# A change to a kernel

A Trainium2 kernel in Tile for eight cores. Each change is traced through the code before it is run; then its result is given, and at the end why.

## The inputs

From the reference program:

~~~python
kernel_name = 'mk_adj_preln_d4_adj_r2_0ffb12'
~~~

The reference program's inputs, by name, type and shape, before any split over the cores:

~~~text
x: bfloat16 [8, 2048, 128]
adj: bfloat16 [2048, 2048]
L0_gnn_W: bfloat16 [128, 128]
L1_gnn_W: bfloat16 [128, 128]
L1_gnn_a: bfloat16 [256, 1]
L2_gnn_Wg0: bfloat16 [128, 128]
L2_gnn_bg0: bfloat16 [128]
L2_gnn_Wg1: bfloat16 [128, 128]
L2_gnn_bg1: bfloat16 [128]
L2_gnn_Wih: bfloat16 [4, 512, 128]
L2_gnn_Whh: bfloat16 [4, 512, 128]
L2_gnn_bih: bfloat16 [4, 512]
L2_gnn_bhh: bfloat16 [4, 512]
L3_gnn_W1: bfloat16 [256, 128]
L3_gnn_b1: bfloat16 [256]
L3_gnn_g1: bfloat16 [256]
L3_gnn_be1: bfloat16 [256]
L3_gnn_W2: bfloat16 [128, 256]
L3_gnn_b2: bfloat16 [128]
L3_gnn_g2: bfloat16 [128]
L3_gnn_be2: bfloat16 [128]
~~~

## The kernel

This version passes the check below.

~~~python
import concourse.bass as bass
from concourse import masks, mybir
from concourse.libnrt import PhysicalAddress, get_dma_mask_from_physical, logical_to_physical_core_id
BF = mybir.dt.bfloat16
F32 = mybir.dt.float32
ALU = mybir.AluOpType
ACT = mybir.ActivationFunctionType
AX = mybir.AxisListType.X
GRP = [list(range(8))]
EPS = 1e-5
def input_shard_spec():
    return {"x": (("core_a", "core_b", "hbm"), None, None)}
def kernel(tc, ins, outs):
    nc = tc.nc
    V, S_, G_, PE, SY = nc.vector, nc.scalar, nc.gpsimd, nc.tensor, nc.sync
    out = outs[0]
    adj = ins["adj"]
    pid = nc.sync.partition_id()
    with (
        tc.sbuf_pool(name="const", bufs=1) as C,
        tc.sbuf_pool(name="work", bufs=1) as W,
        tc.psum_pool(name="ps", bufs=1) as PS,
    ):
        E1 = tc.sbuf_pool(name="early", bufs=1)
        X = E1.__enter__()
        class Ring:
            def __init__(self, banks):
                self.b, self.i = banks, 0
            def __call__(self, shape, dt, name="rb"):
                k = self.b[self.i % len(self.b)]
                self.i += 1
                return PS.tile(shape, dt, name=name, tag=f"b{k}")
        def bank(i, shape=(128, 512), dt=F32, name="bk"):
            return PS.tile(list(shape), dt, name=name, tag=f"b{i}")
        idn = C.tile([128, 128], BF, name="idn")
        masks.make_identity(nc, idn[:])
        ones = C.tile([128, 128], BF, name="ones")
        V.memset(ones[:], 1.0)
        zeros = C.tile([128, 512], BF, name="zeros")
        V.memset(zeros[:], 0.0)
        mhalf = C.tile([128, 16], F32, name="mhalf")
        V.memset(mhalf[:], -0.5)
        def zstart(ps_ap):
            PE.matmul(ps_ap, lhsT=zeros[:, 0:128], rhs=zeros[:, 0:ps_ap.shape[-1]], start=True, stop=False, skip_group_check=True)
        def after(a, b):
            tc.add_manual_dep(a.ins, b.ins.name, mybir.DependencyInfo(mybir.DependencyClass.NoSync, mybir.DependencyReason.DATA), reason="issue order")
        def throttle(a, b):
            tc.add_manual_dep(a.ins, b.ins.name, mybir.DependencyInfo(mybir.DependencyClass.Sync, mybir.DependencyReason.DATA), reason="few loads in flight")
        SM = X.tile([128, 16, 2048], BF, name="SM")
        AT = C.tile([128, 16, 2048], BF, name="AT")
        xin = X.tile([128, 16, 129], BF, name="xin", tag="xin")
        off = pid * 256
        asl, acol = [], []
        for t in range(2):
            a = X.tile([128, 2048], BF, name=f"asl{t}", tag="pt", bufs=2)
            SY.dma_start(out=a[:], in_=adj[bass.ds(off + t * 128, 128), :])
            asl.append(a)
        for t in range(2):
            a = X.tile([128, 8, 256], BF, name=f"acol{t}", tag="ptp", bufs=2)
            SY.dma_start(out=a[:], in_=adj[t * 1024:(t + 1) * 1024, bass.ds(off, 256)].rearrange("(t p) m -> p t m", p=128))
            acol.append(a)
        w0 = C.tile([128, 128], BF, name="w0")
        w1e = C.tile([128, 130], BF, name="w1e")
        wg0 = C.tile([128, 128], BF, name="wg0")
        wg1 = C.tile([128, 128], BF, name="wg1")
        l3w1 = W.tile([128, 2, 128], BF, name="l3w1")
        l3w2 = W.tile([128, 2, 128], BF, name="l3w2")
        rows = W.tile([64, 128], BF, name="rows")
        V.memset(rows[:], 0.0)
        bgr = C.tile([1, 2, 128], BF, name="bgr")
        bg0b = C.tile([128, 128], BF, name="bg0b")
        dgb = C.tile([128, 16, 1], BF, name="dgb")
        rowlist = [("L1_gnn_a", 2), ("L2_gnn_bg0", 1), ("L2_gnn_bg1", 1), ("L3_gnn_g1", 2), ("L3_gnn_be1", 2),
                   ("L3_gnn_g2", 1), ("L3_gnn_be2", 1), ("L2_gnn_bih", 16), ("L2_gnn_bhh", 16)]
        rpos, r = {}, 0
        small = [(w1e[:, 0:128], ins["L1_gnn_W"][:, :])]
        for nm, n in rowlist:
            src = ins[nm]
            src = src.rearrange("a b -> (a b)") if len(src.shape) == 2 else src[:]
            small.append((rows[r:r + n, :], src.rearrange("(r c) -> r c", c=128)))
            rpos[nm] = r
            r += n
        small += [
            (l3w1[:], ins["L3_gnn_W1"].rearrange("(b q) d -> q b d", q=128)),
            (l3w2[:], ins["L3_gnn_W2"].rearrange("q (b h) -> q b h", b=2)),
            (wg0[:], ins["L2_gnn_Wg0"][:, :]), (wg1[:], ins["L2_gnn_Wg1"][:, :]),
            (bg0b[:], ins["L2_gnn_bg0"][:].unsqueeze(0).to_broadcast([128, 128])),
            (bgr[:, 1, :], ins["L2_gnn_bg1"][:].unsqueeze(0)),
            (dgb[:], bass.AP(adj.tensor if hasattr(adj, "tensor") else adj, 0, [[2049, 128], [2049 * 128, 16], [1, 1]]))]
        S_.dma_start(out=xin[:, :, 0:128], in_=ins["x"][0].rearrange("(t p) f -> p t f", p=128))
        S_.dma_start(out=w0[:], in_=ins["L0_gnn_W"][:, :])
        fly = []
        for k in range(16):
            d = SY.dma_start(out=SM[:, k, :], in_=adj[k * 128:(k + 1) * 128, :])
            if 3 <= k < 9:
                throttle(d, fly[k - 3])
            fly.append(d)
            if k >= 8:
                for d, s in small[(k - 8) * 2:(k - 8) * 2 + 2]:
                    SY.dma_start(out=d, in_=s)
        for d, s in small[16:]:
            SY.dma_start(out=d, in_=s)
        tp = Ring([4, 5, 6, 7])
        dpk = W.tile([128, 2, 4], F32, name="dpk")
        for t in range(2):
            rj = W.tile([128, 2048], BF, name="rj", tag="h")
            S_.activation(rj[:], asl[t][:], ACT.Copy, accum_out=dpk[:, t, 2:3])
        pcs = bank(0, [128, 2], name="pcs")
        for t in range(2):
            for j in range(16):
                PE.matmul(pcs[:, t:t + 1], lhsT=acol[j // 8][:, j % 8, t * 128:(t + 1) * 128], rhs=ones[:, 0:1], start=(j == 0), stop=(j == 15), skip_group_check=True)
        V.tensor_copy(dpk[:, :, 3], pcs[:])
        for t in range(2):
            for hf in range(2):
                p = tp([128, 1024], BF)
                for j in range(8):
                    PE.transpose(p[:, j * 128:(j + 1) * 128], acol[hf][:, j, t * 128:(t + 1) * 128], idn[:])
                ssl = W.tile([128, 1024], BF, name="ssl", tag="zc", bufs=3)
                V.tensor_tensor(ssl[:], p[:], asl[t][:, hf * 1024:(hf + 1) * 1024], ALU.add)
                S_.activation(ssl[:], ssl[:], ACT.Relu, accum_out=dpk[:, t, hf:hf + 1])
        ds = W.tile([128, 2], F32, name="ds")
        e0 = W.tile([128, 2], F32, name="e0")
        pk = W.tile([128, 2, 3], F32, name="pk")
        V.tensor_copy(pk[:, :, 1:3], dpk[:, :, 2:4])
        V.tensor_tensor(ds[:], dpk[:, :, 0], dpk[:, :, 1], ALU.add)
        V.tensor_scalar(e0[:], ds[:], 0.0, 2.0, ALU.is_equal, ALU.mult)
        V.scalar_tensor_tensor(ds[:], ds[:], 1.0, e0[:], ALU.mult, ALU.add)
        V.tensor_scalar(ds[:], ds[:], 0.5, None, ALU.mult)
        G_.tensor_tensor(pk[:, :, 0], ds[:], mhalf[:, 0:2], ALU.pow)
        dd = W.tile([128, 16, 3], F32, name="dd")
        with tc.collective(replica_groups=GRP, shared_outs=[dd[:]], sems=1) as cc:
            (recv,) = cc.sems
            n = cc.remote_dma_broadcast_einops(dd[:].rearrange("p (r t) k -> p r (t k)", r=8), pk[:].rearrange("p t k -> p (t k)"), remote_sem=recv, repeat="R p f -> S p R f")
            got_dd = cc.wait_inc(recv, n, acquire=[dd[:]])
        q = C.tile([128, 16], F32, name="q")
        iq = C.tile([128, 16], F32, name="iq")
        nhq = C.tile([128, 16], F32, name="nhq")
        V.tensor_copy(q[:], dd[:, :, 0])
        V.reciprocal(iq[:], q[:])
        V.tensor_scalar(nhq[:], q[:], -0.5, None, ALU.mult)
        xt = C.tile([128, 16, 128], F32, name="xt")
        def ln_stats(src, ts, rs=None):
            nt = len(ts)
            st = W.tile([128, 4, 6], F32, name="st", tag="st", bufs=2)
            mv = W.tile([128, 4, 2], F32, name="mv", tag="mv", bufs=4)
            if rs is None:
                rs = W.tile([128, 4], F32, name="rs", tag="rs", bufs=4)
            for u, t in enumerate(ts):
                V.bn_stats(st[:, u, :], src[:, t, :])
                V.bn_aggr(mv[:, u, :], st[:, u, :])
            V.tensor_scalar(rs[:, 0:nt], mv[:, 0:nt, 1], EPS, None, ALU.add)
            G_.tensor_tensor(rs[:, 0:nt], rs[:, 0:nt], mhalf[:, 0:nt], ALU.pow)
            return mv, rs
        def ln_nb(mv, rs, nt):
            nb = W.tile([128, 4], F32, name="nb", tag="nb", bufs=4)
            V.tensor_scalar(nb[:, 0:nt], mv[:, 0:nt, 0], -1.0, None, ALU.mult)
            G_.tensor_tensor(nb[:, 0:nt], nb[:, 0:nt], rs[:, 0:nt], ALU.mult)
            return nb
        C4 = [list(range(c * 4, c * 4 + 4)) for c in range(4)]
        h = W.tile([128, 16, 128], BF, name="h", tag="h")
        hw = W.tile([128, 16, 129], BF, name="hw", tag="hb")
        rs0 = W.tile([128, 16], F32, name="rs0")
        xb = Ring([1, 2, 3])
        for c in range(4):
            mv, rs = ln_stats(xin[:, :, 0:128], C4[c], rs0[:, c * 4:c * 4 + 4])
            p = xb([128, 512], BF)
            for u, t in enumerate(C4[c]):
                V.tensor_scalar(h[:, t, :], xin[:, t, 0:128], mv[:, u, 0:1], 0.0, ALU.subtract, ALU.max)
                PE.transpose(p[:, u * 128:(u + 1) * 128], h[:, t, :], idn[:])
            hT = W.tile([128, 512], BF, name="hT", tag="zc", bufs=3)
            V.tensor_copy(hT[:], p[:])
            p = xb([128, 4, 128], F32)
            for u, t in enumerate(C4[c]):
                PE.matmul(p[:, u, :], lhsT=hT[:, u * 128:(u + 1) * 128], rhs=w0[:], start=True, stop=True)
            S_.activation(hw[:, c * 4:c * 4 + 4, 0:128], p[:], ACT.Copy)
        hq = W.tile([128, 16, 128], BF, name="hq", tag="h")
        hd = X.tile([128, 16, 128], BF, name="hd", tag="Gr")
        V.tensor_tensor(nhq[:], nhq[:], rs0[:], ALU.mult)
        V.tensor_tensor(iq[:], iq[:], rs0[:], ALU.mult)
        for t in range(16):
            V.tensor_scalar(hq[:, t, :], hw[:, t, 0:128], nhq[:, t:t + 1], None, ALU.mult)
        acc = [bank(i, name="acc") for i in range(4)]
        for c in range(4):
            zstart(acc[c][:])
        def r3(ap):
            return ap.rearrange("p (j c) -> p j c", c=128)
        def mask_step(k):
            kc = slice(k * 128, (k + 1) * 128)
            V.tensor_scalar(SM[:, 0:k + 1, kc], AT[:, 0:k + 1, kc], 0.0, None, ALU.not_equal)
            if k:
                V.tensor_scalar(SM[:, k, 0:k * 128], AT[:, k, 0:k * 128], 0.0, None, ALU.not_equal)
        cols = C.tile([128, 64], F32, name="cols")
        flag = C.tile([1, 1], mybir.dt.int32, name="flag")
        colsb = C.tile([128, 2], BF, name="colsb")
        w1T = C.tile([128, 256], BF, name="w1T")
        w2T = C.tile([128, 2, 128], BF, name="w2T")
        wT = W.tile([128, 128], BF, name="wT")
        lb = C.tile([128, 16], F32, name="lb")
        wa1 = W.tile([128, 1], F32, name="wa1")
        wa1b = C.tile([128, 128], BF, name="wa1b")
        def weight_prep():
            p = tp([128, 1024], BF)
            for j in range(2):
                PE.transpose(p[:, j * 128:(j + 1) * 128], l3w1[:, j, :], idn[:])
                PE.transpose(p[:, 256 + j * 128:256 + (j + 1) * 128], l3w2[:, j, :], idn[:])
            PE.transpose(p[:, 512:640], w1e[:, 0:128], idn[:])
            PE.transpose(p[:, 640:704], rows[:], idn[0:64, 0:64])
            V.tensor_copy(wT[:], p[:, 512:640])
            V.tensor_copy(cols[:], p[:, 640:704])
            V.tensor_copy(colsb[:], p[:, 640:642])
            V.tensor_copy(w1T[:], p[:, 0:256])
            V.tensor_copy(w2T[:], p[:, 256:512].rearrange("p (b c) -> p b c", b=2))
            a0, a1 = rpos["L2_gnn_bih"], rpos["L2_gnn_bhh"]
            V.tensor_tensor(lb[:], cols[:, a0:a0 + 16], cols[:, a1:a1 + 16], ALU.add)
            p = tp([128, 2], F32)
            PE.matmul(p[:], lhsT=wT[:], rhs=colsb[:], start=True, stop=True)
            V.tensor_copy(w1e[:, 128:129], p[:, 1:2])
            V.tensor_copy(w1e[:, 129:130], p[:, 0:1])
            V.tensor_copy(wa1[:], p[:, 0:1])
            V.tensor_scalar(wa1b[:], ones[:], wa1[:, 0:1], None, ALU.mult)
            wsq = W.tile([128, 2], BF, name="wsq")
            V.tensor_tensor(wsq[:], w1e[:, 128:130], w1e[:, 128:130], ALU.mult)
            p = tp([1, 2], F32)
            PE.matmul(p[:], lhsT=ones[:, 0:1], rhs=wsq[:], start=True, stop=True)
            fl = W.tile([1, 2], F32, name="fl")
            V.tensor_scalar(fl[:], p[:], 9.0, None, ALU.is_gt)
            V.tensor_tensor(flag[:], fl[:, 0:1], fl[:, 1:2], ALU.max)
        POOLK = (2, 3, 4, 5, 6, 7, 8, 9, 10, 11, 12, 13)
        def row_part(k):
            sv = SM[:, k, 0:k * 128]
            V.tensor_scalar(sv, sv, 0.0, None, ALU.max)
            for j in range(k):
                PE.matmul(acc[j // 4][:, (j % 4) * 128:(j % 4) * 128 + 128], lhsT=SM[:, k, j * 128:(j + 1) * 128], rhs=hq[:, k, :], start=False, stop=False, skip_group_check=True)
        for k in range(16):
            kc = slice(k * 128, (k + 1) * 128)
            for hf in range(2):
                p = tp([128, 1024], BF)
                for j in range(8):
                    jj = hf * 8 + j
                    PE.transpose(p[:, j * 128:(j + 1) * 128], SM[:, k, jj * 128:(jj + 1) * 128], idn[:])
                S_.activation(AT[:, hf * 8:hf * 8 + 8, kc], r3(p[:]), ACT.Copy)
                n = min(8, k + 1 - hf * 8)
                if n > 0:
                    sv = SM[:, hf * 8:hf * 8 + n, kc]
                    V.tensor_tensor(sv, r3(p[:, 0:n * 128]), sv, ALU.add)
                    V.tensor_scalar(sv, sv, 0.0, None, ALU.max)
            ak = acc[k // 4][:, (k % 4) * 128:(k % 4) * 128 + 128]
            if k:
                sv = SM[:, k, 0:k * 128]
                ti = (G_ if k in POOLK else V).tensor_tensor(sv, sv, AT[:, k, 0:k * 128], ALU.add)
                if k == POOLK[0]:
                    after(ti, got_dd)
            if k > 1:
                row_part(k - 1)
            for j in range(k + 1):
                PE.matmul(ak, lhsT=SM[:, j, kc], rhs=hq[:, j, :], start=False, stop=False, skip_group_check=True)
            if k == 15:
                row_part(15)
            if k >= 5:
                mask_step(k - 5)
            if 6 <= k < 10:
                c = k - 6
                for t in C4[c]:
                    S_.activation(hd[:, t, :], hw[:, t, 0:128], ACT.Copy, scale=iq[:, t:t + 1])
                PE.matmul(acc[c][:], lhsT=idn[:], rhs=hd[:, c * 4:c * 4 + 4, :], start=False, stop=False, skip_group_check=True)
            if k == 11:
                weight_prep()
        x2 = C.tile([128, 16, 128], F32, name="x2")
        h = W.tile([128, 16, 128], BF, name="h", tag="h")
        Gr = X.tile([128, 2048], BF, name="Gr", tag="Gr")
        JORD = [0, 1, 2, 3, 4, 5, 6, 7, 8, 9, 10, 11, 12, 13, 14, 15]
        ATILES = (1, 5, 9)
        PTILES = (2, 6, 10, 14)
        whf = X.tile([128, len(ATILES), 129], BF, name="whf")
        s12 = W.tile([128, 16, 2], F32, name="s12")
        E2 = W.tile([128, 16], F32, name="E2")
        T2 = W.tile([128, 16], F32, name="T2")
        NT2 = W.tile([128, 16], F32, name="NT2")
        F2 = W.tile([128, 16], F32, name="F2")
        tpb = Ring([4, 5, 6, 7])
        lnv = {}
        def stage_a(c):
            r0 = W.tile([128, 4, 128], BF, name="r0", tag="r0", bufs=2)
            for u in range(4):
                t = c * 4 + u
                S_.activation(r0[:, u, :], acc[c][:, u * 128:(u + 1) * 128], ACT.Relu, scale=q[:, t:t + 1])
            (V if c == 0 else G_).tensor_tensor(xt[:, c * 4:c * 4 + 4, :], xin[:, c * 4:c * 4 + 4, 0:128], r0[:], ALU.add)
            mv, rs = ln_stats(xt, C4[c])
            lnv[c] = (mv, rs, ln_nb(mv, rs, 4))
        def stage_b(c):
            mv, rs, nb = lnv[c]
            p = tpb([128, 512], BF)
            for u, t in enumerate(C4[c]):
                if u % 2:
                    V.tensor_scalar(h[:, t, :], xt[:, t, :], mv[:, u, 0:1], rs[:, u:u + 1], ALU.subtract, ALU.mult)
                else:
                    S_.activation(h[:, t, :], xt[:, t, :], ACT.Relu, scale=rs[:, u:u + 1], bias=nb[:, u:u + 1])
                PE.transpose(p[:, u * 128:(u + 1) * 128], h[:, t, :], idn[:])
            hT = W.tile([128, 512], BF, name="hT", tag="zc", bufs=3)
            V.tensor_scalar(hT[:], p[:], 0.0, None, ALU.max)
            p = tpb([128, 512], F32)
            PE.matmul(p[:], lhsT=wa1b[:], rhs=hT[:], start=True, stop=True)
            S_.activation(Gr[:, c * 512:(c + 1) * 512], p[:], ACT.Exp, scale=0.8)
            pw = []
            for v in range(2):
                p = tpb([128, 2, 256], F32)
                pw.append(p)
                cv = slice(c * 4 + v * 2, c * 4 + v * 2 + 2)
                for u in range(2):
                    w = v * 2 + u
                    PE.matmul(p[:, u, 0:130], lhsT=hT[:, w * 128:(w + 1) * 128], rhs=w1e[:], start=True, stop=True)
                S_.activation(E2[:, cv], p[:, :, 128], ACT.Exp)
                S_.activation(T2[:, cv], p[:, :, 128], ACT.Exp, scale=-0.8)
                S_.activation(F2[:, cv], p[:, :, 128], ACT.Exp, scale=0.2)
            c4 = slice(c * 4, c * 4 + 4)
            V.tensor_copy(whx[:, c4, 128], E2[:, c4])
            for v in range(2):
                t0 = c * 4 + v * 2
                V.tensor_tensor(whx[:, t0:t0 + 2, 0:128], pw[v][:, :, 0:128], E2[:, t0:t0 + 2].unsqueeze(2).to_broadcast([128, 2, 128]), ALU.mult)
                for u in range(2):
                    t = t0 + u
                    if t in ATILES:
                        i = ATILES.index(t)
                        S_.activation(whf[:, i, 0:128], pw[v][:, u, 0:128], ACT.Copy, scale=F2[:, t:t + 1])
                        V.tensor_copy(whf[:, i, 128:129], F2[:, t:t + 1])
                V.tensor_copy(s12[:, t0:t0 + 2, :], pw[v][:, :, 128:130])
            V.tensor_scalar(NT2[:, c4], T2[:, c4], -1.0, None, ALU.mult)
        stage_a(0)
        mask_step(11)
        stage_a(1)
        whx = W.tile([128, 16, 129], BF, name="whx", tag="hb")
        stage_b(0)
        stage_a(2)
        mask_step(12)
        stage_b(1)
        stage_a(3)
        mask_step(13)
        stage_b(2)
        mask_step(14)
        stage_b(3)
        mask_step(15)
        att = [bank(i, [128, 387], name="att") for i in range(6)]
        aview = [att[t // 3][:, (t % 3) * 129:(t % 3) * 129 + 129] for t in range(16)]
        for b in range(6):
            zstart(att[b][:])
        pts = {}
        def prep(j):
            kind = "a" if j in ATILES else "p" if j in PTILES else "d"
            pt = X.tile([128, 2048], BF, name="pt" + kind, tag={"a": "pta", "p": "ptp", "d": "pt"}[kind], bufs=2)
            if kind == "a":
                S_.activation(pt[:], Gr[:], ACT.Relu, bias=NT2[:, j:j + 1])
            else:
                V.tensor_scalar(pt[:], Gr[:], T2[:, j:j + 1], None, ALU.max)
            if kind == "p":
                G_.tensor_tensor(pt[:], pt[:], SM[:, j, :], ALU.mult)
            pts[j] = pt
        def finish_(j):
            pt = pts.pop(j)
            if j in ATILES:
                for t in range(16):
                    PE.matmul(aview[t], lhsT=SM[:, j, t * 128:(t + 1) * 128], rhs=whf[:, ATILES.index(j), :], start=False, stop=False, skip_group_check=True)
            if j not in PTILES:
                V.tensor_tensor(pt[:], pt[:], SM[:, j, :], ALU.mult)
            for t in range(16):
                PE.matmul(aview[t], lhsT=pt[:, t * 128:(t + 1) * 128], rhs=whx[:, j, :], start=False, stop=False, skip_group_check=True)
        large = nc.values_load(flag[0:1, 0:1], min_val=0, max_val=1)
        order = [j for j in range(16)]
        early = [j for j in order if j in PTILES or j in ATILES]
        dts = [j for j in order if j not in early]
        prep(PTILES[0])
        prep(ATILES[0])
        done_p = done_a = 1
        for j in order:
            if j in dts:
                prep(j)
            if j in ATILES and done_a < len(ATILES):
                prep(ATILES[done_a])
                done_a += 1
            if j == PTILES[done_p - 1] - 1 and done_p < len(PTILES):
                prep(PTILES[done_p])
                done_p += 1
            finish_(j)
        dinv = C.tile([128, 16], F32, name="dinv")
        V.tensor_tensor(dinv[:], dd[:, :, 1], dd[:, :, 2], ALU.add)
        V.scalar_tensor_tensor(dinv[:], dinv[:], 1.0, dgb[:, :, 0], ALU.add, ALU.subtract)
        G_.tensor_tensor(dinv[:], dinv[:], mhalf[:], ALU.pow)
        E1.__exit__(None, None, None)
        with tc.If(large > 0):
            F_ = tc.sbuf_pool(name="exact", bufs=1, reuse_waits="tile")
            F = F_.__enter__()
            ab = F.tile([128, 2, 128], BF, name="ab")
            SY.dma_start(out=ab[:], in_=bass.AP(ins["L1_gnn_a"].tensor if hasattr(ins["L1_gnn_a"], "tensor") else ins["L1_gnn_a"], 0, [[0, 128], [128, 2], [1, 128]]))
            Wh = F.tile([128, 16, 128], BF, name="Wh")
            sx = F.tile([128, 2, 16], F32, name="sx")
            s2p = F.tile([128, 3, 16], BF, name="s2p")
            res = F.tile([128, 16], F32, name="res")
            s2B = F.tile([128, 2048], F32, name="s2B")
            fr = Ring([6, 7])
            with tc.For_i(0, 16) as t:
                hf = F.tile([128, 128], BF, name="hf", bufs=2)
                V.tensor_scalar(hf[:], h[:, bass.ds(t, 1), :].rearrange("p a f -> p (a f)"), 0.0, None, ALU.max)
                p = fr([128, 128], BF)
                PE.transpose(p[:], hf[:], idn[:])
                hfT = F.tile([128, 128], BF, name="hfT", bufs=2)
                V.tensor_copy(hfT[:], p[:])
                p = fr([128, 128], F32)
                PE.matmul(p[:], lhsT=hfT[:], rhs=w1e[:, 0:128], start=True, stop=True)
                V.tensor_copy(Wh[:, bass.ds(t, 1), :].rearrange("p a f -> p (a f)"), p[:])
                for i in range(2):
                    wj = F.tile([128, 128], F32, name="wj", bufs=2)
                    V.tensor_tensor(wj[:], p[:], ab[:, i, :], ALU.mult)
                    V.tensor_reduce(sx[:, i, bass.ds(t, 1)], wj[:], AX, ALU.add)
            V.tensor_copy(res[:], sx[:, 1, :])
            for i in range(3):
                V.tensor_copy(s2p[:, i, :], res[:])
                if i < 2:
                    V.tensor_tensor(res[:], res[:], s2p[:, i, :], ALU.subtract)
            for c in range(4):
                p = fr([128, 4, 128], F32)
                for u in range(4):
                    for i in range(3):
                        PE.matmul(p[:, u, :], lhsT=s2p[:, i, c * 4 + u:c * 4 + u + 1].to_broadcast([128, 128]), rhs=idn[:], start=(i == 0), stop=(i == 2))
                V.tensor_copy(s2B[:, c * 512:(c + 1) * 512], p[:].rearrange("p u f -> p (u f)"))
            with tc.For_i(0, 16) as t:
                ar = F.tile([128, 2048], BF, name="ar", bufs=2)
                SY.dma_start(out=ar[:], in_=adj[bass.ds(t * 128, 128), :])
                e1 = F.tile([128, 2048], F32, name="e1")
                e2 = F.tile([128, 2048], F32, name="e2")
                V.tensor_scalar(e1[:], s2B[:], sx[:, 0, bass.ds(t, 1)], None, ALU.add)
                V.tensor_scalar(e2[:], e1[:], 0.2, None, ALU.mult)
                V.tensor_tensor(e1[:], e1[:], e2[:], ALU.max)
                V.tensor_scalar(e2[:], ar[:], 0.0, -1e30, ALU.is_equal, ALU.mult)
                V.tensor_tensor(e1[:], e1[:], e2[:], ALU.add)
                mx = F.tile([128, 2], F32, name="mx")
                V.tensor_reduce(mx[:, 0:1], e1[:], AX, ALU.max)
                V.tensor_scalar(mx[:, 0:1], mx[:, 0:1], -1.0, None, ALU.mult)
                V.tensor_scalar(e1[:], e1[:], mx[:, 0:1], -100.0, ALU.add, ALU.max)
                ex = F.tile([128, 2048], BF, name="ex")
                S_.activation(ex[:], e1[:], ACT.Exp)
                V.tensor_scalar(ar[:], ar[:], 0.0, None, ALU.not_equal)
                V.tensor_tensor(ex[:], ex[:], ar[:], ALU.mult)
                V.tensor_reduce(mx[:, 1:2], ex[:], AX, ALU.add)
                V.reciprocal(mx[:, 1:2], mx[:, 1:2])
                exT = F.tile([128, 16, 128], BF, name="exT")
                for hf in range(2):
                    p = fr([128, 8, 128], BF, name="exp")
                    for j in range(8):
                        PE.transpose(p[:, j, :], ex[:, (hf * 8 + j) * 128:(hf * 8 + j + 1) * 128], idn[:])
                    V.tensor_copy(exT[:, hf * 8:hf * 8 + 8, :], p[:])
                p = fr([128, 128], F32)
                for j in range(16):
                    PE.matmul(p[:], lhsT=exT[:, j, :], rhs=Wh[:, j, :], start=(j == 0), stop=(j == 15))
                V.scalar_tensor_tensor(xt[:, bass.ds(t, 1), :].rearrange("p a f -> p (a f)"), p[:], mx[:, 1:2], xt[:, bass.ds(t, 1), :].rearrange("p a f -> p (a f)"), ALU.mult, ALU.add)
            for b in range(6):
                V.memset(att[b][:], 0.0)
                V.memset(att[b][:].rearrange("p (t k) -> p t k", k=129)[:, :, 128], 1.0)
            F_.__exit__(None, None, None)
        rd = W.tile([128, 16], F32, name="rd")
        for b in range(6):
            n = min(3, 16 - b * 3)
            V.reciprocal(rd[:, b * 3:b * 3 + n], att[b][:].rearrange("p (t k) -> p t k", k=129)[:, 0:n, 128])
            for u in range(n):
                t = b * 3 + u
                if u == 2:
                    S_.activation(x2[:, t, :], aview[t][:, 0:128], ACT.Copy, scale=rd[:, t:t + 1])
                    G_.tensor_tensor(x2[:, t, :], x2[:, t, :], xt[:, t, :], ALU.add)
                else:
                    V.scalar_tensor_tensor(x2[:, t, :], aview[t][:, 0:128], rd[:, t:t + 1], xt[:, t, :], ALU.mult, ALU.add)
        E2_ = tc.sbuf_pool(name="late", bufs=1, reuse_waits="tile")
        L = E2_.__enter__()
        AB = [6, 7, 0, 1]
        rg = Ring([2, 3, 4, 5])
        rsb = W.tile([128, 16], BF, name="rsb")
        dinvb = W.tile([128, 16], BF, name="dinvb")
        rsB = L.tile([128, 2048], BF, name="rsB")
        dinvB = L.tile([128, 2048], BF, name="dinvB")
        V.tensor_copy(rsb[:], dd[:, :, 1])
        V.tensor_copy(dinvb[:], dinv[:])
        h = W.tile([128, 16, 128], BF, name="h", tag="h")
        for c in range(4):
            mv, rs = ln_stats(x2, C4[c])
            nb = ln_nb(mv, rs, 4)
            for u, t in enumerate(C4[c]):
                if u % 2:
                    V.tensor_scalar(h[:, t, :], x2[:, t, :], mv[:, u, 0:1], rs[:, u:u + 1], ALU.subtract, ALU.mult)
                    V.tensor_scalar(h[:, t, :], h[:, t, :], 0.0, None, ALU.max)
                else:
                    S_.activation(h[:, t, :], x2[:, t, :], ACT.Relu, scale=rs[:, u:u + 1], bias=nb[:, u:u + 1])
        wihT = L.tile([128, 2048], BF, name="wihT")
        whhT = L.tile([128, 2048], BF, name="whhT")
        wraw = []
        for nm in ("L2_gnn_Wih", "L2_gnn_Whh"):
            src = L.tile([128, 16, 128], BF, name="wraw", tag="wraw", bufs=2)
            SY.dma_start(out=src[:], in_=ins[nm].rearrange("p (g q) h -> q (p g) h", q=128))
            wraw.append(src)
        def lstm_w(i, hf):
            p = rg([128, 1024], BF)
            for j in range(8):
                PE.transpose(p[:, j * 128:(j + 1) * 128], wraw[i][:, hf * 8 + j, :], idn[:])
            S_.activation((wihT, whhT)[i][:, hf * 1024:(hf + 1) * 1024], p[:], ACT.Copy)
        def row_bc(dst, src, c, ring=rg):
            p = ring([128, 512], F32)
            for u in range(4):
                t = c * 4 + u
                PE.matmul(p[:, u * 128:(u + 1) * 128], lhsT=src[:, t:t + 1].to_broadcast([128, 128]), rhs=idn[:], start=True, stop=True)
            S_.activation(dst[:, c * 512:(c + 1) * 512], p[:], ACT.Copy)
        acc = [bank(i, name="acc") for i in AB]
        for m in range(16):
            for c in range(4):
                PE.matmul(acc[c][:], lhsT=h[:, m, :], rhs=AT[:, m, c * 512:(c + 1) * 512], start=(m == 0), stop=(m == 15))
            if 4 <= m < 8:
                row_bc(rsB, rsb, m - 4)
            if 8 <= m < 12:
                lstm_w((m - 8) // 2, m % 2)
        h1 = W.tile([128, 16, 128], BF, name="h1", tag="hb")
        for c in range(4):
            ag = W.tile([128, 512], BF, name="ag", tag="zc" if c % 2 else "r0", bufs=2 + c % 2)
            (S_.activation(ag[:], acc[c][:], ACT.Copy) if c % 2 == 0 else V.tensor_copy(ag[:], acc[c][:]))
            p = rg([128, 4, 128], F32)
            c4 = slice(c * 4, c * 4 + 4)
            for u in range(4):
                t = c * 4 + u
                PE.matmul(p[:, u, :], lhsT=ag[:, u * 128:(u + 1) * 128], rhs=wg0[:], start=True, stop=(c % 2 == 0))
                if c % 2:
                    PE.matmul(p[:, u, :], lhsT=rsB[0:1, t * 128:(t + 1) * 128], rhs=bg0b[0:1, :], start=False, stop=True)
                else:
                    V.scalar_tensor_tensor(h1[:, t, :], bg0b[:], dd[:, t, 1:2], p[:, u, :], ALU.mult, ALU.add)
            if c % 2:
                S_.activation(h1[:, c4, :], p[:], ACT.Relu)
            else:
                V.tensor_scalar(h1[:, c4, :], h1[:, c4, :], 0.0, None, ALU.max)
        hl = L.tile([128, 2048], BF, name="hl")
        LB = [2, 4, 1, 5]
        def l2b(c):
            cs = slice(c * 512, (c + 1) * 512)
            a = bank(LB[c], name="acc")
            for m in range(16):
                PE.matmul(a[:], lhsT=h1[:, m, :], rhs=AT[:, m, cs], start=(m == 0), stop=(m == 15))
            ag = W.tile([128, 512], BF, name="ag", tag="zc", bufs=3)
            V.tensor_copy(ag[:], a[:])
            p = bank(LB[c], name="pm")
            PE.matmul(p[:], lhsT=wg1[:], rhs=ag[:], start=True, stop=False)
            PE.matmul(p[:], lhsT=bgr[:, 1, :], rhs=rsB[0:1, cs], start=False, stop=True)
            V.tensor_scalar(hl[:, cs], p[:], 0.0, None, ALU.max)
        rings = [Ring([6, 7, 0]), Ring([2, 3]), Ring([4, 5])]
        def lstm(pp, lo, hi, half):
            nw = (hi - lo) // pp
            hv = hl[:, lo:lo + nw * pp].rearrange("p (w s) -> p w s", s=pp)
            cst = hprev = None
            for s in range(pp):
                yield s
                g = {}
                for gi in ((0, 2, 3) if s == 0 else (0, 2, 1, 3)):
                    p = rings[half]([128, 512], F32, name="lp")
                    wsl = slice((pp - 1) * 512 + gi * 128, (pp - 1) * 512 + gi * 128 + 128)
                    PE.matmul(p[:, 0:nw], lhsT=wihT[:, wsl], rhs=hv[:, :, s], start=True, stop=(s == 0))
                    if s:
                        PE.matmul(p[:, 0:nw], lhsT=whhT[:, wsl], rhs=hprev[:, 0:nw], start=False, stop=True)
                    gt = L.tile([128, 512], BF, name=f"g{gi}", tag=f"g{gi}{half}", bufs=2)
                    S_.activation(gt[:, 0:nw], p[:, 0:nw], ACT.Tanh if gi == 2 else ACT.Sigmoid,
                                  bias=lb[:, (pp - 1) * 4 + gi:(pp - 1) * 4 + gi + 1])
                    g[gi] = gt
                cn = L.tile([128, 512], BF, name="cn", tag=f"cn{half}", bufs=3)
                V.tensor_tensor(cn[:, 0:nw], g[0][:, 0:nw], g[2][:, 0:nw], ALU.mult)
                if s:
                    V.tensor_tensor(cst[:, 0:nw], cst[:, 0:nw], g[1][:, 0:nw], ALU.mult)
                    V.tensor_tensor(cn[:, 0:nw], cn[:, 0:nw], cst[:, 0:nw], ALU.add)
                cst = cn
                th = L.tile([128, 512], BF, name="th", tag=f"th{half}", bufs=2)
                S_.activation(th[:, 0:nw], cn[:, 0:nw], ACT.Tanh)
                if s == pp - 1:
                    V.tensor_tensor(hv[:, :, s], th[:, 0:nw], g[3][:, 0:nw], ALU.mult)
                else:
                    hprev = L.tile([128, 512], BF, name="hp", tag=f"hp{half}", bufs=2)
                    V.tensor_tensor(hprev[:, 0:nw], th[:, 0:nw], g[3][:, 0:nw], ALU.mult)
        def chain(parts, half):
            for a in parts:
                yield from lstm(*a, half)
        def weave(plan):
            items = []
            for gen, start, end, n in plan:
                items += [(start + (end - start) * i / n, len(items) + i, gen) for i in range(n + 1)]
            for _, _, gen in sorted(items, key=lambda x: x[:2]):
                next(gen, None)
        def jobs(fns):
            for f in fns:
                yield f()
        weave([
            (jobs([lambda c=c: l2b(c) for c in range(4)]), -4, 18, 4),
            (chain([(1, 0, 512), (1, 512, 768), (2, 0, 768), (3, 0, 768), (4, 0, 768)], 0), -1, 42, 11),
            (chain([(1, 768, 1024), (1, 1024, 1536), (2, 768, 1536), (3, 768, 1536), (4, 768, 1536)], 1), 8, 52, 11),
            (chain([(1, 1536, 2048), (2, 1536, 2048), (3, 1536, 2046), (4, 1536, 2048)], 2), 18.1, 60, 10),
            (jobs([lambda c=c: row_bc(dinvB, dinvb, c, rings[0]) for c in range(4)]), 42.1, 44, 4),
        ])
        rings[1] = Ring([3, 2])
        h = W.tile([128, 16, 128], BF, name="h", tag="h")
        acc = [bank(i, name="acc") for i in AB]
        groups = [[0, 1, 2], [3, 4, 5], [6, 7, 8], [9, 10, 11], [12, 13], [14, 15]]
        xr = [rings[1], Ring([2, 3, 4, 5])]
        for gi, ts in enumerate(groups):
            nt = len(ts)
            p = xr[0 if gi < 2 else 1]([128, 512], BF)
            for u, t in enumerate(ts):
                PE.transpose(p[:, u * 128:(u + 1) * 128], hl[:, t * 128:(t + 1) * 128], idn[:])
            tsl = slice(ts[0], ts[-1] + 1)
            V.tensor_tensor(x2[:, tsl, :], x2[:, tsl, :], p[:, 0:nt * 128].rearrange("p (u f) -> p u f", f=128), ALU.add)
            mv, rs = ln_stats(x2, ts)
            V.tensor_tensor(rs[:, 0:nt], rs[:, 0:nt], dinv[:, tsl], ALU.mult)
            nb = ln_nb(mv, rs, nt)
            for u, t in enumerate(ts):
                if gi < 2 or u == 1:
                    V.tensor_scalar(h[:, t, :], x2[:, t, :], mv[:, u, 0:1], rs[:, u:u + 1], ALU.subtract, ALU.mult)
                    V.tensor_scalar(h[:, t, :], h[:, t, :], 0.0, None, ALU.max)
                else:
                    S_.activation(h[:, t, :], x2[:, t, :], ACT.Relu, scale=rs[:, u:u + 1], bias=nb[:, u:u + 1])
            if gi < 5:
                for m in ts:
                    for c in range(4):
                        PE.matmul(acc[c][:], lhsT=h[:, m, :], rhs=AT[:, m, c * 512:(c + 1) * 512], start=(m == 0), stop=False, skip_group_check=True)
        z = L.tile([128, 2, 2048], BF, name="z")
        st1 = W.tile([128, 2, 4, 6], F32, name="st1")
        for c in range(4):
            cs = slice(c * 512, (c + 1) * 512)
            for m in range(14, 16):
                PE.matmul(acc[c][:], lhsT=h[:, m, :], rhs=AT[:, m, cs], start=False, stop=False, skip_group_check=True)
            for u in range(4):
                PE.matmul(acc[c][:, u * 128:(u + 1) * 128], lhsT=h[:, c * 4 + u, :], rhs=idn[:], start=False, stop=True, skip_group_check=True)
            ag = W.tile([128, 512], BF, name="ag", tag="zc", bufs=3)
            V.tensor_tensor(ag[:], acc[c][:], dinvB[:, cs], ALU.mult)
            for b in range(2):
                p = rg([128, 512], F32)
                PE.matmul(p[:], lhsT=w1T[:, b * 128:(b + 1) * 128], rhs=ag[:], start=True, stop=True)
                V.bn_stats(st1[:, b, c, :], p[:])
                S_.activation(z[:, b, cs], p[:], ACT.Copy)
        x3b = W.tile([128, 16, 128], BF, name="x3b", tag="hb")
        x3T = L.tile([128, 2048], BF, name="x3T")
        for c in range(4):
            G_.tensor_copy(x3b[:, c * 4:c * 4 + 4, :], x2[:, c * 4:c * 4 + 4, :])
            p = rg([128, 512], BF)
            for u in range(4):
                PE.transpose(p[:, u * 128:(u + 1) * 128], x3b[:, c * 4 + u, :], idn[:])
            S_.activation(x3T[:, c * 512:(c + 1) * 512], p[:], ACT.Copy)
        def bn_scale(st, nb_, gname, bname, uid):
            ev = W.tile([128, 8, nb_ * 24], F32, name=f"ev{uid}")
            with tc.collective(replica_groups=GRP, shared_outs=[ev[:]], sems=1) as cc:
                (recv,) = cc.sems
                n = cc.remote_dma_broadcast_einops(ev[:], st[:].rearrange("p b c k -> p (b c k)"), remote_sem=recv, repeat="R p f -> S p R f")
                cc.wait_inc(recv, n, acquire=[ev[:]])
            m2 = W.tile([128, nb_, 2], F32, name=f"m2{uid}")
            e2 = W.tile([128, nb_, 192], F32, name=f"e2{uid}")
            sc = W.tile([128, nb_], F32, name=f"sc{uid}")
            bi = W.tile([128, nb_], F32, name=f"bi{uid}")
            for b in range(nb_):
                V.tensor_copy(e2[:, b, :].rearrange("p (r k) -> p r k", r=8), ev[:, :, b * 24:(b + 1) * 24])
                V.bn_aggr(m2[:, b, :], e2[:, b, :])
            V.tensor_scalar(sc[:], m2[:, :, 1], EPS, None, ALU.add)
            G_.tensor_tensor(sc[:], sc[:], mhalf[:, 0:nb_], ALU.pow)
            g0, b0 = rpos[gname], rpos[bname]
            V.tensor_tensor(sc[:], sc[:], cols[:, g0:g0 + nb_], ALU.mult)
            V.tensor_tensor(bi[:], m2[:, :, 0], sc[:], ALU.mult)
            V.tensor_tensor(bi[:], cols[:, b0:b0 + nb_], bi[:], ALU.subtract)
            return sc, bi
        sc1, bi1 = bn_scale(st1, 2, "L3_gnn_g1", "L3_gnn_be1", "a")
        hz = L.tile([128, 2, 2048], BF, name="hz")
        st2 = W.tile([128, 1, 4, 6], F32, name="st2")
        for c in range(4):
            cs = slice(c * 512, (c + 1) * 512)
            o2 = bank(AB[c], name="o2")
            for b in range(2):
                if b == 0:
                    S_.activation(hz[:, b, cs], z[:, b, cs], ACT.Relu, scale=sc1[:, b:b + 1], bias=bi1[:, b:b + 1])
                else:
                    V.tensor_scalar(hz[:, b, cs], z[:, b, cs], sc1[:, b:b + 1], bi1[:, b:b + 1], ALU.mult, ALU.add)
                    V.tensor_scalar(hz[:, b, cs], hz[:, b, cs], 0.0, None, ALU.max)
                PE.matmul(o2[:], lhsT=w2T[:, b, :], rhs=hz[:, b, cs], start=(b == 0), stop=(b == 1))
            V.bn_stats(st2[:, 0, c, :], o2[:])
        ob = L.tile([128, 16, 128], BF, name="ob")
        x3v = x3T[:].rearrange("f (p t) -> f t p", t=16)
        hzv = hz[:].rearrange("f b (p t) -> f b t p", t=16)
        fin = [rg([128, 4, 128], F32, name="fin") for c in range(4)]
        for c in range(4):
            zstart(fin[c][:].rearrange("p u f -> p (u f)"))
            for u in range(4):
                PE.matmul(fin[c][:, u, :], lhsT=x3v[:, c * 4 + u, :], rhs=idn[:], start=False, stop=False, skip_group_check=True)
        sc2, bi2 = bn_scale(st2, 1, "L3_gnn_g2", "L3_gnn_be2", "b")
        dsc = W.tile([128, 128], BF, name="dsc")
        dbi = W.tile([128, 128], BF, name="dbi")
        w2s = W.tile([128, 2, 128], BF, name="w2s")
        V.tensor_scalar(dsc[:], idn[:], sc2[:, 0:1], None, ALU.mult)
        p = bank(6, [128, 128], name="scb")
        PE.matmul(p[:], lhsT=ones[:], rhs=dsc[:], start=True, stop=True)
        V.tensor_scalar(dbi[:], idn[:], bi2[:, 0:1], None, ALU.mult)
        for b in range(2):
            V.tensor_tensor(w2s[:, b, :], w2T[:, b, :], p[:], ALU.mult)
        for c in range(4):
            for u in range(4):
                PE.matmul(fin[c][:, u, :], lhsT=ones[:], rhs=dbi[:], start=False, stop=False, skip_group_check=True)
        for c in range(4):
            for u in range(4):
                for b in range(2):
                    PE.matmul(fin[c][:, u, :], lhsT=hzv[:, b, c * 4 + u, :], rhs=w2s[:, b, :], start=False, stop=True, skip_group_check=True)
            if c % 2:
                S_.activation(ob[:, c * 4:c * 4 + 4, :], fin[c][:], ACT.Copy)
            else:
                V.tensor_copy(ob[:, c * 4:c * 4 + 4, :], fin[c][:])
        obf = ob[:].rearrange("p t f -> p (t f)")
        halves = [AT[:, 0:4, :].rearrange("p a (b c) -> p (a b) c", c=1024), AT[:, 4:8, :].rearrange("p a (b c) -> p (a b) c", c=1024)]
        def route(src, node, rank):
            home = src - src % 8
            a = logical_to_physical_core_id(home + rank, node, trn_type="TRN2")
            b = logical_to_physical_core_id(home, node, trn_type="TRN2")
            return PhysicalAddress.from_phys(b), get_dma_mask_from_physical(a, b)
        with tc.collective(replica_groups=GRP, shared_outs=[halves[0], halves[1]], sems=2) as cc:
            for arm in tc.SwitchCoreId([mybir.EngineType.Pool]):
                rank = arm.logical % 8
                if rank:
                    to, mask = route(arm.logical, arm.node_id_4, rank)
                    for hf in range(2):
                        cc.remote_dma(halves[hf][:, rank, :], obf[:, hf * 1024:(hf + 1) * 1024], remote_sem=cc.sems[hf],
                                      pid=to.pnc, routing_id=to.rid, dma_engine_mask=mask)
                else:
                    cc.wait_entry_barrier(synchronizes=[halves[0], halves[1]])
                    n = sum(bin(route(arm.logical, arm.node_id_4, r)[1]).count("1") for r in range(1, 8))
                    for hf in range(2):
                        cc.wait_inc(cc.sems[hf], n, acquire=[halves[hf]])
        for hf in range(2):
            for b in range(8):
                src = halves[hf][:, b, :] if b else obf[:, hf * 1024:(hf + 1) * 1024]
                (SY if b % 2 else S_).dma_start(out=out[b].rearrange("(p t) f -> p (t f)", p=128)[:, hf * 1024:(hf + 1) * 1024], in_=src)
        E2_.__exit__(None, None, None)
~~~

## The check

Each version is built for the chip and then run in the instruction-level simulator with its race detector on. The run must end, and the outputs must be finite and agree with the reference within bounds. A version can fail by a data race, a semaphore race, a deadlock, NaN or inf, wrong values, a read of memory that it has not written, or a refusal by the build. The simulator fills memory that was never written with NaN and refuses most reads of bytes that still belong to an earlier tile. Tile gives a tile its slot at its first write; tiles of one tag take their slots in the order in which the code first writes them, while other ready work may be reordered; a deadlock over slots is found when the kernel is built.

## Change 1, to the kernel above

~~~diff
--- before.py
+++ after.py
@@ -226,9 +226,21 @@
             V.tensor_scalar(fl[:], p[:], 9.0, None, ALU.is_gt)
             V.tensor_tensor(flag[:], fl[:, 0:1], fl[:, 1:2], ALU.max)
         POOLK = (2, 3, 4, 5, 6, 7, 8, 9, 10, 11, 12, 13)
+        PEK = (14, 15)
+        def row_add(k):
+            sv = SM[:, k, 0:k * 128]
+            if k not in PEK:
+                return (G_ if k in POOLK else V).tensor_tensor(sv, sv, AT[:, k, 0:k * 128], ALU.add)
+            for lo in range(0, k * 128, 512):
+                w = min(512, k * 128 - lo)
+                p = tp([128, 512], F32)
+                PE.matmul(p[:, 0:w], lhsT=idn[:], rhs=AT[:, k, lo:lo + w], start=True, stop=False)
+                PE.matmul(p[:, 0:w], lhsT=idn[:], rhs=SM[:, k, lo:lo + w], start=False, stop=True)
+                S_.activation(SM[:, k, lo:lo + w], p[:, 0:w], ACT.Relu)
         def row_part(k):
             sv = SM[:, k, 0:k * 128]
-            V.tensor_scalar(sv, sv, 0.0, None, ALU.max)
+            if k not in PEK:
+                V.tensor_scalar(sv, sv, 0.0, None, ALU.max)
             for j in range(k):
                 PE.matmul(acc[j // 4][:, (j % 4) * 128:(j % 4) * 128 + 128], lhsT=SM[:, k, j * 128:(j + 1) * 128], rhs=hq[:, k, :], start=False, stop=False, skip_group_check=True)
         for k in range(16):
@@ -246,8 +258,7 @@
                     V.tensor_scalar(sv, sv, 0.0, None, ALU.max)
             ak = acc[k // 4][:, (k % 4) * 128:(k % 4) * 128 + 128]
             if k:
-                sv = SM[:, k, 0:k * 128]
-                ti = (G_ if k in POOLK else V).tensor_tensor(sv, sv, AT[:, k, 0:k * 128], ALU.add)
+                ti = row_add(k)
                 if k == POOLK[0]:
                     after(ti, got_dd)
             if k > 1:
@@ -272,7 +283,6 @@
         ATILES = (1, 5, 9)
         PTILES = (2, 6, 10, 14)
         whf = X.tile([128, len(ATILES), 129], BF, name="whf")
-        s12 = W.tile([128, 16, 2], F32, name="s12")
         E2 = W.tile([128, 16], F32, name="E2")
         T2 = W.tile([128, 16], F32, name="T2")
         NT2 = W.tile([128, 16], F32, name="NT2")
@@ -287,24 +297,27 @@
             (V if c == 0 else G_).tensor_tensor(xt[:, c * 4:c * 4 + 4, :], xin[:, c * 4:c * 4 + 4, 0:128], r0[:], ALU.add)
             mv, rs = ln_stats(xt, C4[c])
             lnv[c] = (mv, rs, ln_nb(mv, rs, 4))
-        def stage_b(c):
+        hts, pws = {}, {}
+        def stage_b1(c):
             mv, rs, nb = lnv[c]
             p = tpb([128, 512], BF)
             for u, t in enumerate(C4[c]):
-                if u % 2:
+                if u == 0:
                     V.tensor_scalar(h[:, t, :], xt[:, t, :], mv[:, u, 0:1], rs[:, u:u + 1], ALU.subtract, ALU.mult)
                 else:
                     S_.activation(h[:, t, :], xt[:, t, :], ACT.Relu, scale=rs[:, u:u + 1], bias=nb[:, u:u + 1])
                 PE.transpose(p[:, u * 128:(u + 1) * 128], h[:, t, :], idn[:])
+            hts[c] = p
+        def stage_b2(c):
             hT = W.tile([128, 512], BF, name="hT", tag="zc", bufs=3)
-            V.tensor_scalar(hT[:], p[:], 0.0, None, ALU.max)
+            V.tensor_scalar(hT[:], hts[c][:], 0.0, None, ALU.max)
             p = tpb([128, 512], F32)
             PE.matmul(p[:], lhsT=wa1b[:], rhs=hT[:], start=True, stop=True)
             S_.activation(Gr[:, c * 512:(c + 1) * 512], p[:], ACT.Exp, scale=0.8)
-            pw = []
+            pws[c] = []
             for v in range(2):
                 p = tpb([128, 2, 256], F32)
-                pw.append(p)
+                pws[c].append(p)
                 cv = slice(c * 4 + v * 2, c * 4 + v * 2 + 2)
                 for u in range(2):
                     w = v * 2 + u
@@ -312,8 +325,9 @@
                 S_.activation(E2[:, cv], p[:, :, 128], ACT.Exp)
                 S_.activation(T2[:, cv], p[:, :, 128], ACT.Exp, scale=-0.8)
                 S_.activation(F2[:, cv], p[:, :, 128], ACT.Exp, scale=0.2)
+        def stage_b3(c):
+            pw = pws[c]
             c4 = slice(c * 4, c * 4 + 4)
-            V.tensor_copy(whx[:, c4, 128], E2[:, c4])
             for v in range(2):
                 t0 = c * 4 + v * 2
                 V.tensor_tensor(whx[:, t0:t0 + 2, 0:128], pw[v][:, :, 0:128], E2[:, t0:t0 + 2].unsqueeze(2).to_broadcast([128, 2, 128]), ALU.mult)
@@ -322,22 +336,30 @@
                     if t in ATILES:
                         i = ATILES.index(t)
                         S_.activation(whf[:, i, 0:128], pw[v][:, u, 0:128], ACT.Copy, scale=F2[:, t:t + 1])
-                        V.tensor_copy(whf[:, i, 128:129], F2[:, t:t + 1])
-                V.tensor_copy(s12[:, t0:t0 + 2, :], pw[v][:, :, 128:130])
+                        G_.tensor_copy(whf[:, i, 128:129], F2[:, t:t + 1])
+            G_.tensor_copy(whx[:, c4, 128], E2[:, c4])
             V.tensor_scalar(NT2[:, c4], T2[:, c4], -1.0, None, ALU.mult)
         stage_a(0)
+        stage_a(1)
         mask_step(11)
-        stage_a(1)
         whx = W.tile([128, 16, 129], BF, name="whx", tag="hb")
-        stage_b(0)
+        stage_b1(0)
         stage_a(2)
+        stage_b2(0)
+        stage_b1(1)
+        stage_a(3)
+        stage_b3(0)
+        stage_b2(1)
+        stage_b1(2)
         mask_step(12)
-        stage_b(1)
-        stage_a(3)
+        stage_b3(1)
+        stage_b2(2)
+        stage_b1(3)
         mask_step(13)
-        stage_b(2)
+        stage_b3(2)
+        stage_b2(3)
         mask_step(14)
-        stage_b(3)
+        stage_b3(3)
         mask_step(15)
         att = [bank(i, [128, 387], name="att") for i in range(6)]
         aview = [att[t // 3][:, (t % 3) * 129:(t % 3) * 129 + 129] for t in range(16)]
@@ -594,9 +616,9 @@
         ])
         rings[1] = Ring([3, 2])
         h = W.tile([128, 16, 128], BF, name="h", tag="h")
-        acc = [bank(i, name="acc") for i in AB]
+        acc = [bank(i, name="acc") for i in AB[:3]]
         groups = [[0, 1, 2], [3, 4, 5], [6, 7, 8], [9, 10, 11], [12, 13], [14, 15]]
-        xr = [rings[1], Ring([2, 3, 4, 5])]
+        xr = [Ring([1]), Ring([2, 3, 4, 5])]
         for gi, ts in enumerate(groups):
             nt = len(ts)
             p = xr[0 if gi < 2 else 1]([128, 512], BF)
@@ -613,9 +635,13 @@
                     V.tensor_scalar(h[:, t, :], h[:, t, :], 0.0, None, ALU.max)
                 else:
                     S_.activation(h[:, t, :], x2[:, t, :], ACT.Relu, scale=rs[:, u:u + 1], bias=nb[:, u:u + 1])
+            if gi == 1:
+                acc.append(bank(AB[3], name="acc"))
+                for m in range(6):
+                    PE.matmul(acc[3][:], lhsT=h[:, m, :], rhs=AT[:, m, 1536:2048], start=(m == 0), stop=False, skip_group_check=True)
             if gi < 5:
                 for m in ts:
-                    for c in range(4):
+                    for c in range(4 if gi > 1 else 3):
                         PE.matmul(acc[c][:], lhsT=h[:, m, :], rhs=AT[:, m, c * 512:(c + 1) * 512], start=(m == 0), stop=False, skip_group_check=True)
         z = L.tile([128, 2, 2048], BF, name="z")
         st1 = W.tile([128, 2, 4, 6], F32, name="st1")
~~~

### Trace

1. Hunks in order.
 - `row_add(k)` replaces the inline add. For k=14,15 (`PEK`) it uses PSUM tiles from `tp` (banks 4–7), two matmuls and an ACT Relu into `SM[:, k, lo:lo+w]`. `row_part` skips its max for those k.
 - The k loop now says `ti = row_add(k)`.
 - `s12` and its copies go.
 - `stage_b` splits into `stage_b1/b2/b3`, handing over through `hts` and `pws`. Only u=0 now runs on VectorE, and two column copies move to GpSimd.
 - Calls of stages and mask steps are reordered.
 - The last adjacency product opens `acc` on banks 6,7,0 only. Its transposes for groups 0,1 use bank 1, and `acc[3]` opens on bank 1 at gi=1 with a catch-up loop over m=0..5.

2. `row_add` shapes. For k=14, k*128=1792: lo=0,512,1024 with w=512, then lo=1536 with w=256. For k=15, 1920: three of 512, then 384. The tile `[128, 512]` F32 is 2048 bytes, one bank. `lhsT=idn` is 128×128 bf16, so each product reproduces its rhs. Start is on the first matmul and stop on the second, over the same columns, so the sum is AT+SM in fp32. The Trainium skill's PSUM page says a `first_mm` matmul clears the bits of the whole bank; is any other open group in it? The open `acc` groups sit in banks 0–3 and the tile owns its bank, so no.

3. Who writes what `row_add(15)` reads? `AT[:, 15, j*128..]` for j<15 was written in iteration j by `S_.activation(AT[:, hf*8:hf*8+8, kc], ...)` with hf=1. `SM[:, 15, 0:1920]` still holds the loaded adjacency: iteration j's column update writes `SM[:, 0..j, kc]`, and row 15 enters only at k=15, in column block 15. The transposes of row 15 that need original values come earlier in the same iteration, and the Relu's write waits on them as a tracked WAR. Each chunk's write covers only columns its own matmuls read. Data are sound.

4. Is the max lost or doubled? Relu gives max(0, AT+SM), rounded to bf16. Before, it was a bf16 add followed by max; the values agree. `row_part(14)` runs at k=15 after `row_add(14)` at k=14, and `row_part(15)` at the end of k=15. `mask_step(10)` at k=15 touches `SM[:, 0:11, blk 10]` and `SM[:, 10, 0:1280]`, not rows 14 or 15. Mask steps 11–15 follow every `row_part` in code.

5. `row_add` returns None for k=14,15; does `after(ti, got_dd)` get it? That runs only at k==`POOLK[0]`=2, where the GpSimd branch returns the instruction. k=1 goes to VectorE as before.

6. Slots of `tp` under `row_add`: each tile is written by two matmuls and read by one activation before the next ring call, so reuse after four calls waits only on earlier work. No cycle.

7. `stage_b` split: do banks held across stages block each other? `tpb` has banks 4,5,6,7 in order. b1(0): hts[0] on 4. b2(0): Gr product on 5, pw on 6 and 7. b1(1): hts[1] on 4; hts[0]'s last reader, the V max in b2(0), is already in code. b3(0) reads 6,7. b2(1): 5,6,7, after b3(0). b1(2): 4, after hts[1] is read in b2(1). b3(1), b2(2): 5,6,7. b1(3): 4. b3(2), b2(3), b3(3). Every slot's old tile has its last access earlier in code than the new first write, so no wait points forward.

8. SBUF rings under the new order. `mv`, `rs` and `nb` have 4 buffers; stage_a(0..3) makes four of each. stage_a(3) comes before b1(2), leaving at most four live. The fifth `mv` waits only on layer 0's use. `st` has 2 buffers and is consumed inside `ln_stats`; `r0` has 2, consumed inside stage_a. hT (`zc`, 3) is made and consumed in b2. stage_a(c) must precede b1(c): order a0,a1,b1(0),a2,b2(0),b1(1),a3,…,b1(2),…,b1(3) satisfies it.

9. `whx` is bound before b3(0) is first called and has its first write there; the old `hb` tile `hw` was last read by the `hd` activations at k≤9. `whx[:, c4, 128]` is now written by `G_.tensor_copy` from `E2` in SBUF, which b2(c) wrote. `whf[:, i, 128:129]` comes from `F2`, also SBUF. The skill's GPSIMD page forbids PSUM operands, and neither copy has one. Each GpSimd core stays in its own partitions. Both columns are written in b3, ahead of every `finish_` matmul. All 16 columns: c4 over c=0..3.

10. The u change: u=1,3 now get Relu with scale and bias, u=0 the unrelued form. hT is maxed with 0 afterwards and the exact branch maxes `h` again, so the result is unchanged. `s12` appears nowhere else: the exact branch builds its own `sx`, and the softmax uses E2, T2, F2. Removing it frees 128 bytes per partition.

11. Last product, gi=0: transposes in bank 1, h[0..2], matmuls for c=0,1,2 with start at m=0. gi=1: a transpose tile again in bank 1, waiting on gi=0's V add into x2. Then h[3..5], `acc[3]` on `AB[3]`=1, first written after the gi=1 transpose tile is read by its V add. The catch-up does m=0..5 on columns 1536:2048 with start at m=0, and the normal loop does c=0..2 for m=3..5.

12. gi=2..4: m=6..13 on all four c, start False. Then 14,15 in the tail, and `stop=True` identity products. `acc[3]` therefore gets m=0..15 exactly once. Does anything take bank 1 after `acc[3]` opens? From gi=2 `xr[1]` uses banks 2–5, as does `rg`; the next bank-1 tile is `o2`, after `acc[3]` is read into ag. Does `acc[:3]` on 6,7,0 wait on something later? Those banks' last tiles are LSTM gates and the four `row_bc` tiles, all earlier. `rings[1]`'s reassignment is simply unused.

13. Weighing: no fault found. The riskiest new access is the held `hts`/`pws` banks across stages; the b1/b2/b3 call order in step 7 closes it, each reader preceding the bank's next first write. Next is `acc[3]` taking over bank 1, closed by `if gi == 1` and `range(4 if gi > 1 else 3)`. The forecast is a pass.

Verdict before the run: it passes the check (chance of passing: 91 in 100).

### Result

The version passed the check.

## Why change 1 passed

A near version deadlocked:

~~~text
concourse.bass_interp.DeadlockException: Deadlock detected!
Tile rb_3204 (needed by I-3205, InstMatmult from kernel.py::626) is waiting for a slot of tag 'b1' of pool 'ps' (bufs=1); all of that tag's slots are held by acc_3165.
If the tiles on a line above must be live at the same time, raise bufs= for their tag or give some of them another tag.
Core 0, ins I-3206, InstMatmult from kernel.py::626 deadlocked waiting for instruction I-3205, InstMatmult from kernel.py::626 to start in instruction I-3206
Core 0, ins I-3207, InstMatmult from kernel.py::626 deadlocked waiting for instruction I-3205, InstMatmult from kernel.py::626 to start in instruction I-3207
[cut]
~~~

From that version to this one:

~~~diff
--- before.py
+++ after.py
@@ -617,5 +617,5 @@
         rings[1] = Ring([3, 2])
         h = W.tile([128, 16, 128], BF, name="h", tag="h")
-        acc = [bank(i, name="acc") for i in AB]
+        acc = [bank(i, name="acc") for i in AB[:3]]
         groups = [[0, 1, 2], [3, 4, 5], [6, 7, 8], [9, 10, 11], [12, 13], [14, 15]]
         xr = [Ring([1]), Ring([2, 3, 4, 5])]
@@ -636,7 +636,11 @@
                 else:
                     S_.activation(h[:, t, :], x2[:, t, :], ACT.Relu, scale=rs[:, u:u + 1], bias=nb[:, u:u + 1])
+            if gi == 1:
+                acc.append(bank(AB[3], name="acc"))
+                for m in range(6):
+                    PE.matmul(acc[3][:], lhsT=h[:, m, :], rhs=AT[:, m, 1536:2048], start=(m == 0), stop=False, skip_group_check=True)
             if gi < 5:
                 for m in ts:
-                    for c in range(4):
+                    for c in range(4 if gi > 1 else 3):
                         PE.matmul(acc[c][:], lhsT=h[:, m, :], rhs=AT[:, m, c * 512:(c + 1) * 512], start=(m == 0), stop=False, skip_group_check=True)
         z = L.tile([128, 2, 2048], BF, name="z")
~~~

The change lets the transposes of groups 0 and 1 use bank 1 (`xr = [Ring([1]), ...]`) while bank 1 is also `AB[3]`, the bank of the fourth accumulator. Tag `b1` has one slot in pool `ps`, and a tile of that tag holds it from its first write until its last accessor has run.

The near version opened all four accumulators with `acc = [bank(i, name="acc") for i in AB]`, so group 0's products wrote `acc[3]` first at m=0. Group 1's transpose tile then needed slot `b1`, and the message says so: `rb_3204` waits for tag `b1`, "held by acc_3165". That accumulator cannot let go, since its later products read `h[:, m, :]` for groups whose normalised rows depend on that very transpose: a cycle.

This version opens only `AB[:3]` at first. `range(4 if gi > 1 else 3)` keeps groups 0 and 1 off the fourth column block, and `acc.append(bank(AB[3], name="acc"))` comes at gi=1 after the transposes' reader, the add into `x2`. The catch-up `for m in range(6)` supplies m=0..5 with `start=(m == 0)`, so no term is lost. From gi=2 the transposes use banks 2 to 5. The one-slot rule comes from the message and Tile's slot allocation.

On a chip. No chip run of this version is shown, and a pass in the simulator leaves that open.

The trace in hindsight. The forecast was right. Steps 11 and 12 decided it: the transposes in bank 1 are read before `acc[3]` is first written, and the m terms add up to 0..15 once. The near version's message confirms that this ordering is the risk. Step 4's "Mask steps 11–15 follow every `row_part` in code" stands on a recount: `mask_step(11)` follows `stage_a(1)`, after the k loop. Step 13 ranks the `hts`/`pws` banks as riskiest and bank 1 second; the near version failed at bank 1. The pass settles, for the build and the simulator, the slot questions of steps 6 to 8.

To carry over. When a one-slot PSUM tag is lent to short-lived tiles beside a long accumulation, check that the accumulator's first write comes after the last reader of those tiles, and that the products it missed are all made up.
